# TensorE schedule of the LSTM step: filler matmuls between bursts, a later input projection, and an earlier first half of the second gate bank

A Trainium2 kernel in raw Bass, reviewed for correctness before it was run.

## The reference

~~~python
import numpy as np
import jax
import jax.numpy as jnp
def _softmax(x, axis=-1):
    return jax.nn.softmax(x, axis=axis)
def _gelu(x):
    return jax.nn.gelu(x, approximate=True)
def _silu(x):
    return jax.nn.silu(x)
def _sigmoid(x):
    return jax.nn.sigmoid(x)
def _layernorm(x, axis=-1, eps=1e-05):
    m = jnp.mean(x, axis=axis, keepdims=True)
    v = jnp.var(x, axis=axis, keepdims=True)
    return (x - m) / jnp.sqrt(v + eps)
def _scatter_add(tgt, idx, src, axis=0):
    return tgt.at[idx].add(src)
def _segment_sum(src, seg, n):
    return jax.ops.segment_sum(src, seg, n)
kernel_name = 'mk_cond_resid_d1_seqx_r4_6d75ab'
def setup_inputs(seed: int=0):
    np.random.seed(seed)
    _w = jnp.asarray
    def _rec_inputs():
        import jax
        import jax.numpy as jnp
        _rk = jax.random.key(seed)
        x = -0.000125 + 0.9999 * jax.random.normal(jax.random.fold_in(_rk, 1), (4, 512, 256), jnp.float32)
        _lenS = 512 - jax.random.randint(jax.random.fold_in(_rk, 7), (4,), 0, max(1, 512 // 4) + 1, jnp.int32)
        _lenS2 = 512 - jax.random.randint(jax.random.fold_in(_rk, 8), (4,), 0, max(1, 512 // 4) + 1, jnp.int32)
        cond_1024 = -0.00493535 + 1.00056 * jax.random.normal(jax.random.fold_in(_rk, 11), (4, 256), jnp.float32)
        return (x, cond_1024)
    x, cond_1024 = _rec_inputs()
    def _L0_cond_setup():
        import jax, jax.numpy as jnp
        import numpy as np
        D = 256
        H = 256
        N = 64
        T = 128
        def _lstm(x, h0, Wx, Wh, b):
            xW = jnp.einsum('ntd,dk->tnk', x, Wx) + b
            c0 = jnp.zeros_like(h0)
            Hdim = h0.shape[1]
            def step(carry, xw_t):
                prev_h, prev_c = carry
                a = xw_t + prev_h @ Wh
                i = jax.nn.sigmoid(a[:, 0:Hdim])
                f = jax.nn.sigmoid(a[:, Hdim:2 * Hdim])
                o = jax.nn.sigmoid(a[:, 2 * Hdim:3 * Hdim])
                g = jnp.tanh(a[:, 3 * Hdim:4 * Hdim])
                next_c = f * prev_c + i * g
                next_h = o * jnp.tanh(next_c)
                return ((next_h, next_c), next_h)
            _, hs = jax.lax.scan(step, (h0, c0), xW)
            return jnp.transpose(hs, (1, 0, 2))
        key = jax.random.key(seed)
        k1, k2, k3, k4 = jax.random.split(key, 4)
        x = jax.random.normal(k1, (N, T, D), dtype=jnp.float32)
        h0 = jax.random.normal(k2, (N, H), dtype=jnp.float32)
        Wx = jax.random.normal(k3, (D, 4 * H), dtype=jnp.float32) / np.sqrt(D)
        Wh = jax.random.normal(k4, (H, 4 * H), dtype=jnp.float32) / np.sqrt(H)
        b = jnp.zeros((4 * H,), dtype=jnp.float32)
        return {'x': x, 'h0': h0, 'Wx': Wx, 'Wh': Wh, 'b': b}
    _L0_cond_all = _L0_cond_setup()
    _L0_cond_in = {k: v for k, v in _L0_cond_all.items() if k in ('Wx', 'Wh', 'b')}
    del _L0_cond_all
    return {'x': x, 'cond_1024': cond_1024, 'L0_cond_Wx': _L0_cond_in['Wx'], 'L0_cond_Wh': _L0_cond_in['Wh'], 'L0_cond_b': _L0_cond_in['b']}
def reference(x, cond_1024, L0_cond_Wx, L0_cond_Wh, L0_cond_b):
    import jax
    import jax.numpy as jnp
    def _L0_cond_ref(x, h0, Wx, Wh, b):
        import jax, jax.numpy as jnp
        import numpy as np
        D = 256
        H = 256
        N = 64
        T = 128
        def _lstm(x, h0, Wx, Wh, b):
            xW = jnp.einsum('ntd,dk->tnk', x, Wx) + b
            c0 = jnp.zeros_like(h0)
            Hdim = h0.shape[1]
            def step(carry, xw_t):
                prev_h, prev_c = carry
                a = xw_t + prev_h @ Wh
                i = jax.nn.sigmoid(a[:, 0:Hdim])
                f = jax.nn.sigmoid(a[:, Hdim:2 * Hdim])
                o = jax.nn.sigmoid(a[:, 2 * Hdim:3 * Hdim])
                g = jnp.tanh(a[:, 3 * Hdim:4 * Hdim])
                next_c = f * prev_c + i * g
                next_h = o * jnp.tanh(next_c)
                return ((next_h, next_c), next_h)
            _, hs = jax.lax.scan(step, (h0, c0), xW)
            return jnp.transpose(hs, (1, 0, 2))
        return _lstm(x, h0, Wx, Wh, b)
    x = x + _L0_cond_ref(x, cond_1024, L0_cond_Wx, L0_cond_Wh, L0_cond_b)
    return x
_drawn_inputs = setup_inputs
def setup_inputs(seed=0):
    import zlib
    import numpy as np
    out = dict(_drawn_inputs(seed))
    spreads = {'L0_cond_b': (0.0, 0.1)}
    factors = {}
    for name, (base, spread) in spreads.items():
        noise = np.random.default_rng([zlib.crc32(name.encode()), seed]).standard_normal(out[name].shape)
        drawn = base * np.exp(spread * noise) if base else spread * noise
        out[name] = jnp.asarray(drawn.astype(out[name].dtype))
    for name, factor in factors.items():
        out[name] = (out[name] * factor).astype(out[name].dtype)
    return out
~~~

## The kernel before

This version passed the check below.

~~~python
import concourse.bass as bass
from concourse import mybir
from contextlib import ExitStack
def lstm_residual_kernel(nc: bass.Bass, x: bass.AP, cond: bass.AP, w_x: bass.AP, w_h: bass.AP, bias: bass.AP,
                         out: bass.AP):
    f32 = mybir.dt.float32
    ACT = mybir.ActivationFunctionType
    ALU = mybir.AluOpType
    N, T, D = x.shape
    Q, M, R = 4, 2, 32
    QD = M * R
    STEPS = R // N
    I, F, O, G = range(4)
    NG = w_h.shape[1] // D
    W = M * R
    BA, BB, BF, BO = range(4)
    ROWS = (BA, BB)
    GC = 4 * W
    AB = (BA, BB)
    CHUNKS = T // STEPS
    DMA = 16
    K = 3
    WIN = R + N
    X_PRODUCT_AT = (3, 4)
    X_PART_AT = STEPS - 2
    UNIT_COLUMNS = slice(GC - 4 * R, GC)
    ctx = ExitStack()
    with ctx:
        def sb(name, shape):
            return ctx.enter_context(nc.sbuf_tensor(name, shape, f32))
        def ps(name, shape):
            return ctx.enter_context(nc.psum_tensor(name, shape, f32))
        def sem(name):
            return ctx.enter_context(nc.semaphore(name))
        wx_raw = sb("wx_raw", [128, M, NG * D])
        wh_raw = sb("wh_raw", [128, M, NG * D])
        wx = sb("wx", [128, M, Q, GC])
        wh = sb("wh", [128, M, Q, GC])
        wh_o = sb("wh_o", [128, M, M, Q * R])
        bias_raw = sb("bias_raw", [128, NG, QD])
        bias_rows = sb("bias_rows", [128, GC])
        ident = sb("ident", [128, 128])
        h0_rows = sb("h0_rows", [128, QD])
        table_probe = sb("table_probe", [128, 2])
        h0_units = sb("h0_units", [128, QD])
        x_next = sb("x_next", [128, QD])
        x_units = sb("x_units", [128, QD])
        x_here = sb("x_here", [128, QD])
        x_part = sb("x_part", [128, GC])
        x_part_units = sb("x_part_units", [128, UNIT_COLUMNS.stop - UNIT_COLUMNS.start])
        tanh_f = sb("tanh_f", [128, M, N])
        tanh_o = sb("tanh_o", [128, M, N])
        half_d = sb("half_d", [128, M, N])
        scan_both = sb("scan_both", [128, M, 2 * K * N])
        scan_in = [scan_both[:, m, :] for m in range(M)]
        cell = sb("cell", [128, M, N, K])
        h_pad = sb("h_pad", [128, M, (STEPS + 1) * WIN])
        h_rows = sb("h_rows", [128, QD])
        y_rows = sb("y_rows", [128, QD])
        gates = {k: ps(f"gates{k}", [128, 512]) for k in ROWS}
        f_units = [ps(f"f_units{m}", [128, 512]) for m in range(M)]
        o_units = [ps(f"o_units{m}", [128, 512]) for m in range(M)]
        x_acc = ps("x_acc", [128, 512])
        a_bank = ps("a_bank", [128, 512])
        turned = {BA: a_bank[:, 0:W], BB: sb("turned_b", [128, W])[:]}
        tanh_c = [a_bank[:, W:W + N], sb("tanh_c1", [128, N])[:]]
        wx_loaded = [sem(f"wx_loaded{b}") for b in range(M)]
        wh_loaded = [sem(f"wh_loaded{b}") for b in range(M)]
        bias_loaded = sem("bias_loaded")
        h0_loaded = sem("h0_loaded")
        zeroed = sem("zeroed")
        ident_zeroed = sem("ident_zeroed")
        ident_made = sem("ident_made")
        wx_made = sem("wx_made")
        wh_made = sem("wh_made")
        bias_made = sem("bias_made")
        h0_turned = sem("h0_turned")
        x_next_loaded = sem("x_next_loaded")
        x_turned = sem("x_turned")
        x_here_loaded = sem("x_here_loaded")
        x_acc_done = sem("x_acc_done")
        x_part_made = sem("x_part_made")
        x_part_turned = sem("x_part_turned")
        h_turned_back = sem("h_turned_back")
        y_made = sem("y_made")
        y_stored = sem("y_stored")
        gates_done = {k: sem(f"gates_done{k}") for k in ROWS}
        gates_turned = {k: sem(f"gates_turned{k}") for k in ROWS}
        o_done = [sem(f"o_done{m}") for m in range(M)]
        f_done = [sem(f"f_done{m}") for m in range(M)]
        tanh_f_done = [sem(f"tanh_f_done{m}") for m in range(M)]
        forgotten = [sem(f"forgotten{m}") for m in range(M)]
        tanh_ig_done = [sem(f"tanh_ig_done{m}") for m in range(M)]
        kept_done = sem("kept_done")
        o_tanh_done = sem("o_tanh_done")
        cell_done = [sem(f"cell_done{m}") for m in range(M)]
        tanh_done = [sem(f"tanh_done{m}") for m in range(M)]
        h_done = [sem(f"h_done{m}") for m in range(M)]
        block = ctx.enter_context(nc.Block())
        def columns_of(k):
            return slice(k * W, (k + 1) * W)
        def h_at(m, t):
            at = (t % STEPS + 1) * WIN
            return h_pad[:, m, at:at + N]
        def h_stationary(m, t):
            start = STEPS * WIN if t == 0 else t * R
            return h_pad[:, m, start:start + R]
        def x_quadrant(ap, t0, q):
            return ap[:, bass.ds(t0, STEPS), q * QD:(q + 1) * QD].rearrange("n t c -> t n c")
        @block.sync
        def _(sp):
            def load_weights(raw, w, loaded):
                for b in range(M):
                    for q in range(Q):
                        at = q * QD + b * R
                        sp.dma_start(raw[q * R:(q + 1) * R, b, :], w[at:at + R, :]).then_inc(loaded[b], DMA)
            load_weights(wx_raw, w_x, wx_loaded)
            for q in range(Q):
                sp.dma_start(x_next[q * R:(q + 1) * R, :], x_quadrant(x, 0, q)).then_inc(x_next_loaded, DMA)
            load_weights(wh_raw, w_h, wh_loaded)
            def load_next(chunk):
                sp.wait_ge(x_turned, chunk)
                for q in range(Q):
                    sp.dma_start(x_next[q * R:(q + 1) * R, :],
                                 x_quadrant(x, chunk * STEPS, q)).then_inc(x_next_loaded, DMA)
            def load_here(chunk):
                for q in range(Q):
                    sp.dma_start(x_here[q * R:(q + 1) * R, :],
                                 x_quadrant(x, chunk * STEPS, q)).then_inc(x_here_loaded, DMA)
            def store(chunk):
                sp.wait_ge(y_made, chunk + 1)
                for q in range(Q):
                    sp.dma_start(x_quadrant(out, chunk * STEPS, q),
                                 y_rows[q * R:(q + 1) * R, :]).then_inc(y_stored, DMA)
                sp.wait_ge(y_stored, (chunk + 1) * (Q * DMA))
            load_next(1)
            load_here(0)
            with sp.Fori(0, CHUNKS - 2) as k:
                load_next(k + 2)
                store(k)
                load_here(k + 1)
            store(CHUNKS - 2)
            load_here(CHUNKS - 1)
            store(CHUNKS - 1)
        @block.gpsimd
        def _(pool):
            nc.gpsimd.memset(ident[:], 0.0).then_inc(ident_zeroed, 1)
            pool.wait_ge(ident_zeroed, 1)
            nc.gpsimd.affine_select(out=ident[:], in_=ident[:], compare_op=ALU.not_equal, fill=1.0, base=0,
                                    pattern=[[-1, 128]], channel_multiplier=1).then_inc(ident_made, 1)
        @block.scalar
        def _(act):
            for q in range(Q):
                act.dma_start(bias_raw[q * R:(q + 1) * R, :, :],
                              bias.rearrange("(g q c) -> q g c", g=NG, q=Q)[q:q + 1, :, :].broadcast_to(
                                  [R, NG, QD])).then_inc(bias_loaded, DMA)
            act.wait_ge(zeroed, 1)
            for q in range(Q):
                act.dma_start(h0_rows[q * R:q * R + N, :], cond[:, q * QD:(q + 1) * QD]).then_inc(h0_loaded, DMA)
            nc.scalar.activation(table_probe[:, 1:2], table_probe[:, 0:1], ACT.Tanh)
            act.wait_ge(zeroed, 2)
            def of_step(k, t):
                return turned[k].rearrange("p (g c) -> p g c", g=M)[:, :, t * N:(t + 1) * N]
            with act.Fori(0, T, STEPS) as t0:
                for t in range(STEPS):
                    now = t0 + (t + 1)
                    for m in range(M):
                        act.wait_ge(f_done[m], now)
                        nc.scalar.activation(tanh_f[:, m, :], f_units[m][:, t * N:(t + 1) * N], ACT.Tanh).then_inc(tanh_f_done[m], 1)
                        act.wait_ge(gates_turned[AB[m]], now)
                        gap = K * N - 1
                        at = K - 1
                        ig = scan_in[m][:, at:at + 2 * gap].rearrange("p (g c) -> p g c", g=2)[:, :, 0:K * (N - 1) + 1:K]
                        nc.scalar.activation(ig, of_step(AB[m], t), ACT.Tanh).then_inc(tanh_ig_done[m], 1)
                    for m in range(M):
                        act.wait_ge(o_done[m], now)
                        nc.scalar.activation(tanh_o[:, m, :], o_units[m][:, t * N:(t + 1) * N], ACT.Tanh).then_inc(o_tanh_done, 1)
                        act.wait_ge(cell_done[m], now)
                        nc.scalar.activation(tanh_c[m], cell[:, m, :, K - 1], ACT.Tanh, scale=0.5).then_inc(tanh_done[m], 1)
                    nc.scalar.activation(half_d[:], cell[:, :, :, K - 1], ACT.Copy, scale=0.5).then_inc(kept_done, 1)
        @block.vector
        def _(dve):
            def permute(made, raw, factor):
                nc.vector.tensor_scalar(made[:, :, columns_of(BF)], raw[:, F, :, :], 0.5 * factor, None, ALU.mult)
                pairs = made[:, :, BA * W:(BB + 1) * W].rearrange("p q (m g r) -> p q m g r", m=M, g=2)
                for place, (gate, half) in enumerate(((G, 1.0), (I, 0.5))):
                    nc.vector.tensor_scalar(pairs[:, :, :, place, :], raw[:, gate, :, :].rearrange("p q (m r) -> p q m r", m=M),
                                            half * factor, None, ALU.mult)
                return nc.vector.tensor_scalar(made[:, :, columns_of(BO)], raw[:, O, :, :], 0.5 * factor, None, ALU.mult)
            def make_wh_o(b):
                return nc.vector.tensor_scalar(wh_o[:, b, :, :].rearrange("p m (q r) -> p q m r", q=Q),
                                               wh_raw[:, b, O * D:(O + 1) * D].rearrange("p (q m r) -> p q m r", q=Q, m=M),
                                               0.25, None, ALU.mult)
            def permute_matrix(made, raw, b, factor, loaded):
                dve.wait_ge(loaded[b], Q * DMA)
                return permute(made[:, b, :, :], raw[:, b, :].rearrange("p (g q c) -> p g q c", g=NG, q=Q), factor)
            def make_x_part(chunk):
                dve.wait_ge(x_acc_done, chunk + 1)
                nc.vector.tensor_tensor(x_part[:], x_acc[:, 0:GC], bias_rows[:], ALU.add).then_inc(x_part_made, 1)
            def turn_x_part(chunk):
                dve.wait_ge(x_part_made, chunk + 1)
                nc.vector.transpose(x_part_units[:], x_part[:, UNIT_COLUMNS]).then_inc(x_part_turned, 1)
            nc.vector.memset(table_probe[:], 0.0)
            nc.vector.memset(h0_rows[:], 0.0).then_inc(zeroed, 1)
            nc.vector.memset(half_d[:], 0.0)
            for m in range(M):
                nc.vector.memset(scan_in[m][:, 0:K * N:K], 0.0)
                nc.vector.memset(scan_in[m][:, 1:K * N:K], 1.0)
                nc.vector.memset(scan_in[m][:, K * N:2 * K * N:K], 1.0)
            nc.vector.memset(h_pad[:], 0.0).then_inc(zeroed, 1)
            for b in range(M):
                permute_matrix(wx, wx_raw, b, 1.0, wx_loaded).then_inc(wx_made, 1)
            dve.wait_ge(x_next_loaded, Q * DMA)
            nc.vector.transpose(x_units[:], x_next[:]).then_inc(x_turned, 1)
            dve.wait_ge(bias_loaded, Q * DMA)
            permute(bias_rows[:].rearrange("p (q c) -> p q c", q=1),
                    bias_raw[:].rearrange("p g (q c) -> p g q c", q=1), 1.0).then_inc(bias_made, 1)
            permute_matrix(wh, wh_raw, 0, 0.5, wh_loaded).then_inc(wh_made, 1)
            make_wh_o(0).then_inc(wh_made, 1)
            dve.wait_ge(bias_made, 1)
            make_x_part(0)
            turn_x_part(0)
            permute_matrix(wh, wh_raw, 1, 0.5, wh_loaded).then_inc(wh_made, 1)
            make_wh_o(1).then_inc(wh_made, 1)
            dve.wait_ge(h0_loaded, Q * DMA)
            nc.vector.transpose(h0_units[:], h0_rows[:]).then_inc(h0_turned, 1)
            dve.wait_ge(h0_turned, 1)
            for m in range(M):
                nc.vector.tensor_scalar(h_at(m, -1), h0_units[:, m * R:m * R + N],
                                        2.0, None, ALU.mult).then_inc(h_done[m], 1)
            def turn_back(chunk):
                for m in range(M):
                    dve.wait_ge(h_done[m], chunk * STEPS + (STEPS + 1))
                nc.vector.transpose(h_rows[:], h_pad[:, :, WIN:].rearrange("p m (t c) -> p m t c", c=WIN)[:, :, :, 0:N]
                                    ).then_inc(h_turned_back, 1)
            def residual(chunk):
                dve.wait_ge(h_turned_back, chunk + 1)
                dve.wait_ge(x_here_loaded, (chunk + 1) * (Q * DMA))
                nc.vector.scalar_tensor_tensor(out=y_rows[:], in0=h_rows[:], scalar=0.5, in1=x_here[:],
                                               op0=ALU.mult, op1=ALU.add).then_inc(y_made, 1)
            def step(chunk, t, first, ahead):
                now = chunk * STEPS + (t + 1)
                if not first and t == 0:
                    turn_back(chunk - 1)
                if not first and t == 1:
                    residual(chunk - 1)
                if ahead and t == 2:
                    dve.wait_ge(x_next_loaded, (chunk + 2) * (Q * DMA))
                    nc.vector.transpose(x_units[:], x_next[:]).then_inc(x_turned, 1)
                if ahead and t == X_PART_AT:
                    make_x_part(chunk + 1)
                if ahead and t == X_PART_AT + 1:
                    turn_x_part(chunk + 1)
                def turn(k):
                    dve.wait_ge(gates_done[k], now)
                    nc.vector.transpose(turned[k], gates[k][:, 0:W]).then_inc(gates_turned[k], 1)
                def forget(m):
                    dve.wait_ge(tanh_f_done[m], now)
                    nc.vector.scalar_tensor_tensor(out=scan_in[m][:, K * N + K - 1:2 * K * N:K], in0=tanh_f[:, m, :], scalar=1.0,
                                                   in1=half_d[:, m, :], op0=ALU.add, op1=ALU.mult).then_inc(forgotten[m], 1)
                def update(m):
                    dve.wait_ge(forgotten[m], now)
                    dve.wait_ge(tanh_ig_done[m], now)
                    nc.vector.tensor_tensor_scan(cell[:, m, :, :].rearrange("p n k -> p (n k)"), scan_in[m][:, 0:K * N],
                                                 scan_in[m][:, K * N:2 * K * N], 0.0, ALU.mult,
                                                 ALU.add).then_inc(cell_done[m], 1)
                def hidden(m):
                    dve.wait_ge(tanh_done[m], now)
                    nc.vector.scalar_tensor_tensor(out=h_at(m, t), in0=tanh_o[:, m, :], scalar=1.0,
                                                   in1=tanh_c[m], op0=ALU.add,
                                                   op1=ALU.mult).then_inc(h_done[m], 1)
                turn(BA)
                forget(0)
                turn(BB)
                update(0)
                forget(1)
                update(1)
                hidden(0)
                hidden(1)
            for t in range(STEPS):
                step(0, t, True, True)
            with dve.Fori(1, CHUNKS - 1) as k:
                for t in range(STEPS):
                    step(k, t, False, True)
            for t in range(STEPS):
                step(CHUNKS - 1, t, False, False)
            turn_back(CHUNKS - 1)
            residual(CHUNKS - 1)
        @block.tensor
        def _(pe):
            def x_product(b, chunk):
                if b == 0:
                    pe.wait_ge(x_turned, chunk + 1)
                for q in range(Q):
                    last = nc.tensor.matmul(x_acc[q * R:(q + 1) * R, 0:GC], x_units[:, b * R:(b + 1) * R],
                                            wx[:, b, q, :], start=b == 0, stop=b == M - 1,
                                            tile_position=(0, q * R), skip_group_check=True)
                if b == M - 1:
                    last.then_inc(x_acc_done, 1)
            def inject(k):
                for q in range(Q):
                    nc.tensor.matmul(gates[k][q * R:(q + 1) * R, 0:W], ident[:, q * R:(q + 1) * R],
                                     x_part[:, columns_of(k)], start=True, stop=False,
                                     tile_position=(0, q * R), skip_group_check=True)
            def inject_units(bank, k, m):
                at = k * W + m * R - UNIT_COLUMNS.start
                for q in range(Q):
                    nc.tensor.matmul(bank[q * R:(q + 1) * R, 0:R], ident[:, q * R:(q + 1) * R],
                                     x_part_units[:, at:at + R], start=True, stop=False,
                                     tile_position=(0, q * R), skip_group_check=True)
            def inject_o(m):
                at = BO * W + m * R - UNIT_COLUMNS.start
                for p in range(Q // 2):
                    nc.tensor.matmul(o_units[m][p * 2 * R:(p + 1) * 2 * R, 0:R], ident[:, p * 2 * R:(p + 1) * 2 * R],
                                     x_part_units[:, at:at + R], start=True, stop=False,
                                     tile_position=(0, p * 2 * R), skip_group_check=True)
            def inject_early():
                for k in ROWS:
                    inject(k)
                for m in range(M):
                    inject_units(f_units[m], BF, m)
            def step(chunk, t, ahead):
                now = chunk * STEPS + (t + 1)
                def rows(b, k, columns=slice(0, W)):
                    for q in range(Q):
                        last = nc.tensor.matmul(gates[k][q * R:(q + 1) * R, columns], h_stationary(b, t),
                                                wh[:, b, q, k * W + columns.start:k * W + columns.stop],
                                                start=False, stop=b == M - 1,
                                                tile_position=(0, q * R), skip_group_check=True)
                    return last
                def units(b, bank, k, m):
                    at = k * W + m * R
                    for q in range(Q):
                        last = nc.tensor.matmul(bank[q * R:(q + 1) * R, t * N:(t + 1) * N], wh[:, b, q, at:at + R],
                                                h_at(b, t - 1), start=False, stop=b == M - 1,
                                                tile_position=(0, q * R), skip_group_check=True)
                    return last
                def o_part(b, m):
                    for p in range(Q // 2):
                        last = nc.tensor.matmul(o_units[m][p * 2 * R:(p + 1) * 2 * R, t * N:(t + 1) * N],
                                                wh_o[:, b, m, p * 2 * R:(p + 1) * 2 * R],
                                                h_at(b, t - 1), start=False, stop=b == M - 1,
                                                tile_position=(0, p * 2 * R), skip_group_check=True)
                    return last
                pe.wait_ge(h_done[0], now)
                rows(0, BA)
                units(0, f_units[0], BF, 0)
                pe.wait_ge(h_done[1], now)
                rows(1, BA).then_inc(gates_done[BA], 1)
                units(1, f_units[0], BF, 0).then_inc(f_done[0], 1)
                rows(0, BB)
                rows(1, BB).then_inc(gates_done[BB], 1)
                units(0, f_units[1], BF, 1)
                units(1, f_units[1], BF, 1).then_inc(f_done[1], 1)
                if t == 0:
                    for m in range(M):
                        inject_o(m)
                for m in range(M):
                    o_part(0, m)
                    o_part(1, m).then_inc(o_done[m], 1)
                if ahead and t in X_PRODUCT_AT:
                    x_product(X_PRODUCT_AT.index(t), chunk + 1)
                if ahead and t == STEPS - 1:
                    for k in ROWS:
                        pe.wait_ge(gates_turned[k], now)
                    for m in range(M):
                        pe.wait_ge(tanh_f_done[m], now)
                    pe.wait_ge(x_part_turned, chunk + 2)
                    inject_early()
            pe.wait_ge(wx_made, M)
            for b in range(M):
                x_product(b, 0)
            pe.wait_ge(ident_made, 1)
            pe.wait_ge(zeroed, 2)
            pe.wait_ge(x_part_turned, 1)
            inject_early()
            pe.wait_ge(wh_made, 2 * M)
            with pe.Fori(0, CHUNKS - 1) as k:
                for t in range(STEPS):
                    step(k, t, True)
            for t in range(STEPS):
                step(CHUNKS - 1, t, False)
_INS = ['x', 'cond_1024', 'L0_cond_Wx', 'L0_cond_Wh', 'L0_cond_b']
def kernel(**inputs):
    import numpy as _np
    import concourse.bacc as _bacc
    from concourse import mybir as _mybir
    from concourse.bass_utils import run_bass_kernel_spmd as _run
    nc = _bacc.Bacc("TRN2", target_bir_lowering=False, num_devices=1)
    arrays, args = {}, []
    for name in _INS:
        a = _np.ascontiguousarray(inputs[name])
        arrays[f"in_{name}_dram"] = a
        args.append(nc.dram_tensor(f"in_{name}_dram", a.shape, _mybir.dt.from_np(a.dtype), kind="ExternalInput").ap())
    shape = inputs["x"].shape
    args.append(nc.dram_tensor("out_dram", shape, _mybir.dt.float32, kind="ExternalOutput").ap())
    lstm_residual_kernel(nc, *args)
    r = _run(nc, [arrays], core_ids=[0])
    return r.results[0]["out_dram"]
~~~

## The change

The change keeps TensorE active through the waits of the recurrent step, so that its clock does not fall back between bursts. A small matmul with a zero stationary operand writes zeros to the unused upper half of the `x_acc` bank in every step that has no input projection. The projection of the next chunk moves from steps 3 and 4 to steps 4 and 5. The first half of the `BB` gate product is issued as soon as the first half of the hidden state is ready.

~~~diff
--- before.py
+++ after.py
@@ -20,9 +20,9 @@
     CHUNKS = T // STEPS
     DMA = 16
     K = 3
     WIN = R + N
-    X_PRODUCT_AT = (3, 4)
+    X_PRODUCT_AT = (4, 5)
     X_PART_AT = STEPS - 2
     UNIT_COLUMNS = slice(GC - 4 * R, GC)
     ctx = ExitStack()
     with ctx:
@@ -54,8 +54,9 @@
         scan_both = sb("scan_both", [128, M, 2 * K * N])
         scan_in = [scan_both[:, m, :] for m in range(M)]
         cell = sb("cell", [128, M, N, K])
         h_pad = sb("h_pad", [128, M, (STEPS + 1) * WIN])
+        zeros = sb("zeros", [128, R])
         h_rows = sb("h_rows", [128, QD])
         y_rows = sb("y_rows", [128, QD])
         gates = {k: ps(f"gates{k}", [128, 512]) for k in ROWS}
         f_units = [ps(f"f_units{m}", [128, 512]) for m in range(M)]
@@ -202,8 +203,10 @@
                 nc.vector.transpose(x_part_units[:], x_part[:, UNIT_COLUMNS]).then_inc(x_part_turned, 1)
             nc.vector.memset(table_probe[:], 0.0)
             nc.vector.memset(h0_rows[:], 0.0).then_inc(zeroed, 1)
             nc.vector.memset(half_d[:], 0.0)
+            nc.vector.memset(zeros[:], 0.0)
+            nc.vector.memset(x_acc[:], 0.0)
             for m in range(M):
                 nc.vector.memset(scan_in[m][:, 0:K * N:K], 0.0)
                 nc.vector.memset(scan_in[m][:, 1:K * N:K], 1.0)
                 nc.vector.memset(scan_in[m][:, K * N:2 * K * N:K], 1.0)
@@ -318,8 +321,11 @@
                 for k in ROWS:
                     inject(k)
                 for m in range(M):
                     inject_units(f_units[m], BF, m)
+            def keep_busy():
+                nc.tensor.matmul(x_acc[0:R, GC:2 * GC], zeros[:], wh[:, 0, 0, :], start=False, stop=True,
+                                 tile_position=(0, 0), skip_group_check=True)
             def step(chunk, t, ahead):
                 now = chunk * STEPS + (t + 1)
                 def rows(b, k, columns=slice(0, W)):
                     for q in range(Q):
@@ -344,12 +350,12 @@
                     return last
                 pe.wait_ge(h_done[0], now)
                 rows(0, BA)
                 units(0, f_units[0], BF, 0)
+                rows(0, BB)
                 pe.wait_ge(h_done[1], now)
                 rows(1, BA).then_inc(gates_done[BA], 1)
                 units(1, f_units[0], BF, 0).then_inc(f_done[0], 1)
-                rows(0, BB)
                 rows(1, BB).then_inc(gates_done[BB], 1)
                 units(0, f_units[1], BF, 1)
                 units(1, f_units[1], BF, 1).then_inc(f_done[1], 1)
                 if t == 0:
@@ -359,15 +365,22 @@
                     o_part(0, m)
                     o_part(1, m).then_inc(o_done[m], 1)
                 if ahead and t in X_PRODUCT_AT:
                     x_product(X_PRODUCT_AT.index(t), chunk + 1)
+                elif ahead and t == X_PART_AT:
+                    pe.wait_ge(x_part_made, chunk + 2)
+                    keep_busy()
+                elif t < STEPS - 1 or not ahead:
+                    keep_busy()
                 if ahead and t == STEPS - 1:
                     for k in ROWS:
                         pe.wait_ge(gates_turned[k], now)
                     for m in range(M):
                         pe.wait_ge(tanh_f_done[m], now)
                     pe.wait_ge(x_part_turned, chunk + 2)
                     inject_early()
+                    keep_busy()
+            pe.wait_ge(zeroed, 2)
             pe.wait_ge(wx_made, M)
             for b in range(M):
                 x_product(b, 0)
             pe.wait_ge(ident_made, 1)
~~~

## The check

The check is the build for the chip, then a run in the instruction-level simulator with its race detector on. The run must end, and the outputs must be finite and agree with the reference within bounds. The ways it can end:

A. it passes
B. a data race: two accesses to the same memory (SBUF, PSUM or DRAM) that nothing orders, a PSUM bank conflict among them
C. a semaphore race: a wait that different increments can meet, or an increment or clear that is not ordered with a wait and can change what the wait sees
D. deadlock or hang: instructions wait on each other for ever, whether the build finds the cycle, the simulator stops, or the run times out
E. NaN or inf turns up in an output or on the way
F. wrong values: finite, but they differ from the reference by more than the check allows
G. a read of memory that was never written or still holds another tile's data, or an access out of bounds
H. the build refuses the kernel: no space, an operand or instruction that the hardware rules do not allow, or a check of the builder such as low-precision accumulation
I. the chip stops the program with an error

## The review, before the run

Sizes: N=4, R=32, STEPS=8, CHUNKS=64, W=64, GC=256. All eight PSUM banks are in use: gates 2, f_units 2, o_units 2, `x_acc`, `a_bank`.

**`x_acc` shared by the filler and the projection (least trusted).** `keep_busy` writes `x_acc[0:R, GC:2 * GC]`. VectorE reads `x_acc[:, 0:GC]` in `make_x_part`. The columns are disjoint but the bank is the same, and the Trainium skill's PSUM page makes any overlap of two engines in one bank and quadrant a collision, so order is required.
- In chunk c with `ahead`, TensorE runs fillers at t=0..3, projection halves at t=4 and t=5, and a filler at t=6. The last filler follows `inject_early()` at t=7.
- The VectorE read sits at t=6, behind `dve.wait_ge(x_acc_done, chunk + 1)` called with chunk+1. It needs c+2, which the t=5 projection gives. Every earlier filler precedes that matmul in TensorE order.
- No filler runs at t=5. The t=6 filler stands behind `pe.wait_ge(x_part_made, chunk + 2)`, and the read itself raises that count: one from the prologue plus one per chunk makes c+2.
- The prologue read is closed by `pe.wait_ge(x_part_turned, 1)`, since the turn waits for `x_part_made`.
- The last chunk has `ahead` false. It runs a filler in all eight steps, and nothing reads `x_acc` any more.

**Deadlock from the new wait.** VectorE reaches `make_x_part(c+1)` at the head of step 6, before `turn(BA)`. It needs only the t=5 projection, which does not depend on step 6 of TensorE. There is no cycle.

**Accumulate bits.** The filler uses `start=False`. The projection's b=0 matmul starts the group and clears quadrant 0 of the whole bank. The next filler overwrites with zeros and later ones add zeros. It sets bits only in columns 256..511. It cannot clear the projection's bits between b=0 and b=1, and no filler runs between those two steps.

**Initial values.** `zeros` and `x_acc` are memset before the `h_pad` memset that gives the second `zeroed` increment. The new `pe.wait_ge(zeroed, 2)` stands before the first projection, so the `x_acc` memset cannot race it. The passing version relied on the same in-order argument for `table_probe`. VectorE waits for nothing from TensorE before that increment. `wh[:, 0, 0, :]` is complete after `pe.wait_ge(wh_made, 2 * M)`, so the product is exactly zero.

**`rows(0, BB)` ahead of `h_done[1]`.** It reads `h_stationary(0, t)`, which holds only m=0 data. It writes `gates[BB]`, last read by `turn(BB)` of step t-1. That turn precedes `hidden(0)` in VectorE order, and `h_done[0] >= now` needs `hidden(0)` of step t-1. At t=0, injection also waited on `gates_turned`. `gates_done[BB]` is still raised by the last b=1 matmul. The order b=0 then b=1 is kept, so rounding is unchanged.

**Moved projection.** `x_units` is turned at t=2 and `x_product(0, …)` waits for `x_turned`, now at t=4. The next overwrite of `x_units` follows `make_x_part`, which waited for `x_acc_done`. `x_part` is rewritten at t=6, after the prior `inject_early` reads, through that same wait. `x_part_units` is rewritten at t=7, after the t=0 `inject_o`.

**Shapes and space.** The stationary operand is [128, 32], the moving one [128, 256] and the output [32, 256] fp32 inside one bank at column tile 0. `zeros` costs 128 bytes per partition.

**Semaphores.** `x_part_made` has one producer and gains a second waiter. It is never cleared.

Chances: A 92%, B 3%, C 1%, D 1%, E 0.5%, F 1%, G 0.5%, H 0.7%, I 0.3%.

Forecast: A

## The result

The version passed the check. It also gave the right result on a Trainium2 chip.

## An earlier try

An earlier version of this change failed with a data race:

~~~text
PsumBankConflict: PSUM bank conflict (core 0): DVE READ(x_acc) and the earlier PE WRITE(x_acc) both use PSUM bank 6, partitions 0-31, and nothing orders them: the earlier instruction is PE instruction #280 and engine DVE is only synchronized with PE instructions through #279. Two engines may not access one 2048-byte PSUM bank within the same 32-partition quadrant at the same time, reads included and whether or not their bytes overlap (here partitions 0-31 on PE and 0-127 on DVE): the bank is one single-ported RAM per partition and the hardware does not arbitrate. On trn2 the NEFF runs to completion and NRT reports TRAINIUM_NC_ERROR_TYPE_PSUM_COLLISION (NRT_EXEC_COMPLETED_WITH_ERR, code 1004), a colliding read can return corrupted data and a colliding Activation or DVE write is mostly dropped; measured for every pairing of a PE write, an Activation read or write and a DVE read or write in one block, clean across quadrants and across banks. Order the two with a semaphore wait, or put them on different banks. (neuron-cc's scheduler fences such pairs, in a pass concourse does not run; Tile serializes the accesses to each PSUM bank.)
[cut]
~~~

From that version to this one:

~~~diff
--- before.py
+++ after.py
@@ -21,7 +21,7 @@
     DMA = 16
     K = 3
     WIN = R + N
-    X_PRODUCT_AT = (3, 4)
+    X_PRODUCT_AT = (4, 5)
     X_PART_AT = STEPS - 2
     UNIT_COLUMNS = slice(GC - 4 * R, GC)
     ctx = ExitStack()
~~~

## Which parts matter

Each of these was run through the same check:

- the change without its part at lines 24 to 24 (from `X_PRODUCT_AT = (3, 4)`) of the kernel before: failed with a data race ("PsumBankConflict: PSUM bank conflict (core 0): DVE READ(x_acc) and the earlier PE WRITE(x_acc) both use PSUM bank 6, partitions 0-31, and nothing orders them: the earlier instruction is PE instruction #280 and engine DVE is only synchronized with PE instructions through #279. Two engines may not access one 2048-byte PSUM bank within the same 32-partition quadrant at the same time, reads included and whether or not their bytes overlap (here partitions 0-31 on PE and 0-127 on DVE): the bank is one single-ported RAM per partition and the hardware does not a")
- the change without its part at lines 363 to 370 (from `if ahead and t == STEPS - 1:`) of the kernel before: passed the check

## Why

The decisive place is the `x_acc` bank. `keep_busy()` writes its upper columns in quadrant 0, and `make_x_part` reads its lower columns over all partitions. Disjoint columns do not separate the two: the tool message reports a conflict "reads included and whether or not their bytes overlap". Every filler must therefore be ordered before or after the VectorE read at step 6.

**Fillers before the read.** The read stands behind `dve.wait_ge(x_acc_done, chunk + 1)`, whose argument here is the next chunk. The increment comes from the last matmul of the second projection half. With `X_PRODUCT_AT = (4, 5)` that matmul closes TensorE's work in step 5. The fillers of steps 0 to 3 precede it in TensorE order. Steps 4 and 5 take the projection branch of the `if`/`elif` chain, so they issue no filler.

**Fillers after the read.** The step 6 filler follows `pe.wait_ge(x_part_made, chunk + 2)`. The count starts with one from the prologue and gains one per chunk, so only this chunk's read can satisfy the wait. The filler after `inject_early()` comes later still in TensorE order.

**The slip that breaks it.** The earlier try differed only in `X_PRODUCT_AT = (3, 4)`, and leaving that one line out of the change fails with the same message. In that version `x_acc_done` is raised in step 4, and step 5 falls to `elif t < STEPS - 1 or not ahead:`. That branch issues a filler after the last `o_part` of the step.

VectorE then reaches step 6 through `hidden(1)`, which waits for `tanh_done[1]`. ScalarE raises `tanh_done[1]` only after `act.wait_ge(o_done[m], now)`. This chain covers TensorE up to the last `o_part` and stops one instruction short of the filler. The message has the same shape: the conflict is with #280 and synchronization reaches #279. The wait on `x_part_made` was already present in that try. It protects only fillers issued after it, so it could not help.

**The early `rows(0, BB)`.** It overwrites nothing still being read. `turn(BB)` of the previous step precedes `hidden(0)` in VectorE order, and `pe.wait_ge(h_done[0], now)` waits for `hidden(0)`. Issuing it ahead of `h_done[0]` would remove that order; not run.

**Values.** The stationary operand is all zeros and the target columns are never read, so the filler adds nothing to the result. With `start=False` it does not clear the accumulate bits of the projection's columns. With `start=True` it would clear the accumulate bits, not the data, of quadrant 0 of the bank. No filler sits between the two projection halves, so by the code this would not disturb their sum; it was not run.

**The part left out.** The run without the part at lines 363 to 370 passed. By the hunk's line count this removes the last `keep_busy()` and the new `pe.wait_ge(zeroed, 2)`. The printed range does not settle whether the `elif` fillers just before line 363 went as well. Either way the new wait is not needed for the check: `pe.wait_ge(wx_made, M)` already waits for VectorE instructions that stand after the `x_acc` memset.

No run tests whether the `x_acc` memset is needed, nor the step 6 filler without its wait. By the code, TensorE's other waits in step 6 are on `h_done`, which VectorE raises before the read, so without the `x_part_made` wait that filler would be unordered with the read.

## On a chip

This version also gave the right result on a Trainium2 chip, so no wrong values were seen there. A simulator pass leaves open whether the fillers keep TensorE at its full clock: nothing shown times the kernel, and the purpose rests on the Trainium skill's page "TensorE: Matmul & The Clock Gate", which describes idle gaps lowering the clock.

## The review in hindsight

The forecast was right, and the deciding step was ranking the shared `x_acc` bank first and placing every filler against the VectorE read. The line "No filler runs at t=5. The t=6 filler stands behind `pe.wait_ge(x_part_made, chunk + 2)`" names both conditions. The run with `(3, 4)` restored confirms the first: a filler in step 5 is exactly the unordered write.

The review treated the moved projection mainly as a question of `x_units` and `x_part` reuse in its own paragraph. It did not say that the move is what empties step 5 of a filler and so removes the unordered write.

One smaller point: it credits `pe.wait_ge(zeroed, 2)` with keeping the `x_acc` memset ahead of the first projection. That is true, but the existing `wx_made` wait already does it through VectorE order, and the run without the new wait passed.

## What to carry to other kernels

When filler work is added to a PSUM bank that another engine reads, list every filler against that read and find the semaphore edge on each side; disjoint columns give no protection, as the Trainium skill's page "PSUM — Partial Sum Buffer" also states. A completion increment on a matmul covers the matmuls before it on TensorE and not an access issued after it; for such an access, look for a later increment that the reader waits for before it reads, or for a wait on the read itself before the access. When a producer moves by one step, check which branch the vacated and the newly taken steps now fall into.
